# A change to a kernel

A Trainium2 kernel in Tile for eight cores. Each change is traced through the code before it is run; then its result is given, and at the end why.

## The inputs

From the reference program:

~~~python
kernel_name = 'mk_prb_d1_jaxref_r8_ab6775'
_drawn_inputs = setup_float32
def setup_float32(seed: int=0):
    np.random.seed(seed)
    _w = jnp.asarray
    def _L0_attn_setup():
        import jax, jax.numpy as jnp
        import numpy as np
        NUM_HEADS = 16
        PAD_ID = 0.0
        key = jax.random.key(0)
        ks = jax.random.split(key, 9)
        B, T, C = (2, 256, 128)
        x = jax.random.normal(ks[0], (B, T, C), dtype=jnp.float32)
        lim = (6.0 / (C + C)) ** 0.5
        def w(k):
            return jax.random.uniform(k, (C, C), dtype=jnp.float32, minval=-lim, maxval=lim)
        def b(k):
            return jax.random.uniform(k, (C,), dtype=jnp.float32)
        return {'x': x, 'wq_w': w(ks[1]), 'wq_b': b(ks[2]), 'wk_w': w(ks[3]), 'wk_b': b(ks[4]), 'wv_w': w(ks[5]), 'wv_b': b(ks[6]), 'wo_w': w(ks[7]), 'wo_b': b(ks[8])}
    _L0_attn_in = _L0_attn_setup()
    def _L0_ffn_setup():
        import jax, jax.numpy as jnp
        import numpy as np
        N_EXP = 8
        TOP_K = 2
        CAPACITY_FACTOR = 1.25
        key = jax.random.key(0)
        ks = jax.random.split(key, 5)
        B, T, D = (4, 128, 128)
        H = 4 * D
        E = N_EXP
        x = jax.random.normal(ks[0], (B, T, D), jnp.float32)
        gate_w = jax.random.normal(ks[1], (D, E), jnp.float32) * 0.02
        c_fc = jax.random.normal(ks[2], (E, D, H), jnp.float32) * 0.02
        fc_bias = jnp.zeros((E, 1, H), jnp.float32)
        c_proj = jax.random.normal(ks[3], (E, H, D), jnp.float32) * 0.02
        proj_bias = jnp.zeros((E, 1, D), jnp.float32)
        return dict(x=x, gate_w=gate_w, c_fc=c_fc, fc_bias=fc_bias, c_proj=c_proj, proj_bias=proj_bias)
    _L0_ffn_in = _L0_ffn_setup()
    _d = {'L0_attn_x': _L0_attn_in['x'], 'L0_attn_wq_w': _L0_attn_in['wq_w'], 'L0_attn_wq_b': _L0_attn_in['wq_b'], 'L0_attn_wk_w': _L0_attn_in['wk_w'], 'L0_attn_wk_b': _L0_attn_in['wk_b'], 'L0_attn_wv_w': _L0_attn_in['wv_w'], 'L0_attn_wv_b': _L0_attn_in['wv_b'], 'L0_attn_wo_w': _L0_attn_in['wo_w'], 'L0_attn_wo_b': _L0_attn_in['wo_b'], 'L0_ffn_gate_w': _L0_ffn_in['gate_w'], 'L0_ffn_c_fc': _L0_ffn_in['c_fc'], 'L0_ffn_fc_bias': _L0_ffn_in['fc_bias'], 'L0_ffn_c_proj': _L0_ffn_in['c_proj'], 'L0_ffn_proj_bias': _L0_ffn_in['proj_bias']}
    _x0 = _d['L0_attn_x']
    _d['L0_attn_x'] = jax.random.normal(jax.random.fold_in(jax.random.key(0), 1), (8, 512, 128), dtype=_x0.dtype)
    del _x0
    return _d
def setup_float32(seed=0):
    import zlib
    import numpy as np
    out = dict(_drawn_inputs(seed))
    spreads = {'L0_ffn_fc_bias': (0.0, 0.625), 'L0_ffn_proj_bias': (0.0, 0.1)}
    factors = {'L0_attn_wk_b': 8.0}
    for name, (base, spread) in spreads.items():
        noise = np.random.default_rng([zlib.crc32(name.encode()), seed]).standard_normal(out[name].shape)
        drawn = base * np.exp(spread * noise) if base else spread * noise
        out[name] = jnp.asarray(drawn.astype(out[name].dtype))
    for name, factor in factors.items():
        out[name] = (out[name] * factor).astype(out[name].dtype)
    return out
def setup_inputs():
    return {k: jnp.asarray(v).astype(jnp.bfloat16) for k, v in setup_float32(0).items()}
~~~

## The kernel

This version passes the check below.

~~~python
from contextlib import ExitStack
import numpy as np
import concourse.bass as bass
import concourse.tile as tile
from concourse import mybir
from concourse.libnrt import (
    PhysicalAddress,
    get_dma_mask_from_physical,
    logical_to_physical_core_id,
)
F32 = mybir.dt.float32
BF = mybir.dt.bfloat16
U32 = mybir.dt.uint32
F16 = mybir.dt.float16
ALU = mybir.AluOpType
ACTF = mybir.ActivationFunctionType
AX = mybir.AxisListType
ET = mybir.EngineType
GROUPS = [list(range(8))]
ALL = ("core_a", "core_b", "hbm")
C0 = 192
HC = C0 // 2
NS = 8 * C0
def input_shard_spec():
    return {"L0_attn_x": (ALL, None, None)}
def b3(ap, shape, pat, **kw):
    return ap.rearrange(pat, **kw).to_broadcast(shape)
def kernel(tc, ins, outs):
    nc = tc.nc
    x = ins["L0_attn_x"]
    out = outs[0]
    CAP = 1280.0
    SCALE = 8 ** -0.5
    LIM = (80.0 / SCALE) ** 2 / 128
    V_ = nc.vector
    G_ = nc.gpsimd
    A_ = nc.scalar
    T_ = nc.tensor
    lt = np.zeros((8, 8), np.float32)
    for p in range(8):
        lt[p, :p] = 1.0
    lt_dram = nc.inline_tensor(lt, name="lt_tab")
    yd = nc.dram_tensor("yd", [NS, 128], BF)
    with (
        tc.sbuf_pool(name="const", bufs=1) as cp,
        tc.sbuf_pool(name="work", bufs=1) as wp,
        tc.sbuf_pool(name="pp", bufs=5) as pp,
        tc.psum_pool(name="psS", bufs=2) as psS,
        tc.psum_pool(name="psV", bufs=1) as psV,
        tc.psum_pool(name="psM", bufs=1) as psM,
        tc.psum_pool(name="psG", bufs=2) as psG,
        tc.manual_schedule(),
        ExitStack() as stack,
    ):
        Y = wp.tile([HC, 16, 128], BF, name="Y")
        Yg = wp.tile([128, 2, 4, 128], BF, name="Yg")
        xgT = wp.tile([128, NS], BF, name="xgT")
        fin = [wp.tile([128, 256], BF, name=f"fin{h}") for h in range(2)]
        acc = wp.tile([128, 4, 128], F32, name="acc")
        NG = 13
        units = [("x", n) for n in range(NG)] + [("g", e) for e in range(8)] + [("x", n) for n in range(NG, 32)]
        live = {}
        hs = {}
        pvs = {}
        def pre_unit(u):
            if u >= len(units):
                return
            kind, n = units[u]
            S = psS.tile([128, 4, 256], F32, name="S", tag="S")
            live[u] = [S, None]
            if kind == "x":
                j, g, kt = n // 8, n % 8 // 4, n % 4
                for i in range(2):
                    if j < 2:
                        q_ = QM[:, :, 128 * j:128 * (j + 1)]
                    else:
                        q_ = QM[:, :, 256:512].rearrange("c i (b p) -> c i b p", p=128)[:, :, :, 64 * (j - 2):64 * (j - 1)]
                    T_.matmul(S[:, 2 * i:2 * i + 2, :].rearrange("p a b -> p (a b)"),
                              lhsT=KM[2 * g + i][:, 128 * kt:128 * (kt + 1)], rhs=q_, start=True, stop=True)
            else:
                for t in range(4):
                    T_.matmul(S[:, t, 0:C0], lhsT=W1[:, n, t:512:4], rhs=xgT[:, C0 * n:C0 * (n + 1)],
                              start=True, stop=True)
        def act_unit(u):
            kind, n = units[u]
            S = live[u][0]
            if kind == "x":
                P = pp.tile([128, 8, 128], BF, name="P", tag="P")
                A_.activation(P[:].rearrange("p h q -> p (h q)"), S[:].rearrange("p a b -> p (a b)"), ACTF.Exp,
                              scale=SCALE if n else sc0[:])
            else:
                P = pp.tile([128, 4, C0], BF, name="H", tag="H")
                A_.activation(P[:], S[:, :, 0:C0], ACTF.Gelu)
            live[u][1] = P
        def post_unit(u):
            kind, n = units[u]
            P = live.pop(u)[1]
            if kind == "x":
                j, g, kt = n // 8, n % 8 // 4, n % 4
                if n % 8 == 0:
                    pvs[j] = psV.tile([128, 16, 9], F32, name="pv", tag="pv")
                for i in range(8):
                    h = 8 * g + i
                    T_.matmul(pvs[j][:, h, :], lhsT=P[:, i, :], rhs=V[:, kt, h, :],
                              start=(n % 8 == 0 and i == 0), stop=(kt == 3), skip_group_check=True)
            else:
                hs[n] = P
        def y_half(q):
            n, hf = q // 2, q % 2
            if q % 4 == 0:
                pvs["y"] = psG.tile([HC, 4, 128], F32, name="y", tag="g")
            y = pvs["y"]
            for t in range(4):
                T_.matmul(y[:, q % 4, :], lhsT=hs[n][:, t, HC * hf:HC * (hf + 1)], rhs=W2[:, n, t, :],
                          start=(t == 0), stop=(t == 3))
            if q % 4 == 3:
                e2 = n // 2
                V_.tensor_tensor(Y[:, 4 * e2:4 * e2 + 4, :].rearrange("p (e f) d -> p e f d", f=2),
                                 y[:].rearrange("p (e f) d -> p e f d", f=2),
                                 b3(pb[0:HC, 2 * e2:2 * e2 + 2, :], [HC, 2, 2, 128], "p e (o d) -> p e o d", o=1), op=ALU.add)
                nc.sync.dma_start(out=yd[4 * HC * e2:4 * HC * (e2 + 1), :].rearrange("(c p) d -> p c d", p=HC),
                                  in_=Y[:, 4 * e2:4 * e2 + 4, :])
        ot = {}
        def fin1(j, half=2):
            pv = pvs[j]
            if half != 1:
                ot[j] = wp.tile([128, 16, 8], BF, name=f"o{j}")
            sl = [slice(0, 8), slice(8, 16), slice(0, 16)][half]
            n = sl.stop - sl.start
            rec = wp.tile([128, 16], F32, name=f"rec{j}{half}")
            V_.reciprocal(rec[:, sl], pv[:, sl, 8])
            V_.tensor_tensor(ot[j][:, sl, :], pv[:, sl, 0:8], b3(rec[:, sl], [128, n, 8], "p (h o) -> p h o", o=1), op=ALU.mult)
        def fin2(j):
            pso = psM.tile([128, 128], BF, name="pso", tag="m")
            T_.transpose(pso[:], ot[j][:].rearrange("p h d -> p (h d)"), ident[:])
            oT = wp.tile([128, 128], BF, name=f"oT{j}")
            V_.tensor_scalar(oT[:], pso[:], colsT[:, 1:2], None, op0=ALU.add)
            ot[j] = oT
        def fin3(j):
            psa = psM.tile([128, 256], F32, name="psa", tag="m")
            if j < 2:
                T_.matmul(psa[:, 0:128], lhsT=ot[j][:], rhs=WT[:, 3, :], start=True, stop=True)
                V_.scalar_tensor_tensor(acc[:, j, :], psa[:, 0:128], good[:], acc[:, j, :], op0=ALU.mult, op1=ALU.add)
            else:
                sl = slice(64 * (j - 2), 64 * (j - 1))
                for b in range(2):
                    T_.matmul(psa[sl, 128 * b:128 * (b + 1)], lhsT=ot[j][:, 64 * b:64 * (b + 1)], rhs=WT[:, 3, :],
                              start=True, stop=True)
                V_.scalar_tensor_tensor(fin[1][sl, :], psa[sl, :], good[sl, :], acc[sl, 2:4, :].rearrange("p j d -> p (j d)"),
                                        op0=ALU.mult, op1=ALU.add)
        eps = cp.tile([128, 1], F32, name="eps")
        V_.memset(eps[:], 1e-5)
        ones = cp.tile([128, 128], BF, name="ones")
        V_.memset(ones[:], 1.0)
        eps4 = cp.tile([128, 4], F32, name="eps4")
        V_.memset(eps4[:], 1e-5)
        mhalf = cp.tile([128, 4], F32, name="mhalf")
        V_.memset(mhalf[:], -0.5)
        scr = cp.tile([128, 1], F32, name="scr")
        A_.activation(scr[:], eps[:], ACTF.Exp)
        KM = [wp.tile([128, 512], BF, name=f"KM{r}") for r in range(4)]
        QM = wp.tile([128, 4, 512], BF, name="QM")
        V_.memset(KM[0][:], 0.0)
        V_.memset(KM[1][:], 0.0)
        outbuf = [cp.tile([128, 8, 256], BF, name=f"outbuf{h}") for h in range(2)]
        V_.memset(outbuf[0][:], 0.0)
        onesf = cp.tile([128, 128], F32, name="onesf")
        V_.memset(onesf[:], 1.0)
        good = cp.tile([128, 1], F32, name="good")
        V_.memset(good[:], 1.0)
        ident = cp.tile([128, 128], BF, name="ident")
        G_.memset(ident[:], 0.0)
        G_.affine_select(out=ident[:], in_=ident[:], compare_op=ALU.not_equal, fill=1.0, base=0,
                         pattern=[[-1, 128]], channel_multiplier=1)
        hm = cp.tile([128, 16], F32, name="hm")
        G_.memset(hm[:], 1.0)
        G_.affine_select(out=hm[:], in_=hm[:], compare_op=ALU.is_ge, fill=0.0, base=0,
                         pattern=[[-8, 16]], channel_multiplier=1)
        G_.affine_select(out=hm[:], in_=hm[:], compare_op=ALU.is_ge, fill=0.0, base=7,
                         pattern=[[8, 16]], channel_multiplier=-1)
        hm4 = cp.tile([128, 4], F32, name="hm4")
        V_.tensor_reduce(hm4[:], hm[:].rearrange("p (r i) -> p i r", i=4), axis=AX.X, op=ALU.add)
        hx = cp.tile([128, 4, 128], BF, name="hx")
        G_.tensor_copy(hx[:], b3(hm4[:], [128, 4, 128], "p (h o) -> p h o", o=1))
        X = cp.tile([128, 4, 128], BF, name="X")
        nc.sync.dma_start(out=X[:], in_=x[:, :, :].rearrange("a (p j) c -> p (a j) c", j=4))
        W4 = [cp.tile([128, 128], BF, name=f"W4{i}") for i in range(4)]
        colb = cp.tile([128, 2], BF, name="colb")
        gw = cp.tile([128, 8], BF, name="gw")
        nc.sync.dma_start(out=W4[0][:], in_=ins["L0_attn_wq_w"][:, :])
        nc.sync.dma_start(out=W4[1][:], in_=ins["L0_attn_wk_w"][:, :])
        nc.sync.dma_start(out=colb[:, 0:1], in_=ins["L0_attn_wq_b"][:].rearrange("(c o) -> c o", o=1))
        nc.sync.dma_start(out=W4[2][:], in_=ins["L0_attn_wv_w"][:, :])
        nc.sync.dma_start(out=gw[:], in_=ins["L0_ffn_gate_w"][:, :])
        nc.sync.dma_start(out=W4[3][:], in_=ins["L0_attn_wo_w"][:, :])
        nc.sync.dma_start(out=colb[:, 1:2], in_=ins["L0_attn_wv_b"][:].rearrange("(c o) -> c o", o=1))
        W1 = cp.tile([128, 8, 512], BF, name="W1")
        W1b = cp.tile([128, 8, 512], BF, name="W1b")
        nc.sync.dma_start(out=W1[127:128, :, :], in_=ins["L0_ffn_fc_bias"][:, :, :].rearrange("e o h -> o e h"))
        for h in range(2):
            sl = slice(4 * h, 4 * h + 4)
            nc.sync.dma_start(out=W1[0:127, sl, :], in_=ins["L0_ffn_c_fc"][sl, 0:127, :].rearrange("e d h -> d e h"))
            nc.sync.dma_start(out=W1b[0:127, sl, :],
                              in_=ins["L0_ffn_c_fc"][sl, 127:128, :].rearrange("e o h -> o e h").broadcast_to([127, 4, 512]))
        px = psS.tile([128, 2, 512], F32, name="px", tag="S")
        pst = psV.tile([128, 4, 128], BF, name="pst", tag="pv")
        pK = psG.tile([128, 512], F32, name="pK", tag="g")
        psw = psG.tile([128, 4, 128], BF, name="psw", tag="g")
        pA = psM.tile([128, 128], F32, name="pA", tag="m")
        st = wp.tile([128, 4, 6], F32, name="st")
        mv = wp.tile([128, 4, 2], F32, name="mv")
        rstd = wp.tile([128, 4], F32, name="rstd")
        ve = wp.tile([128, 4], F32, name="ve")
        xn = wp.tile([128, 4, 128], BF, name="xn")
        xT = wp.tile([128, 512], BF, name="xT")
        xnT = wp.tile([128, 512], BF, name="xnT")
        qT = wp.tile([128, 512], BF, name="qT")
        colsT = cp.tile([128, 2], F32, name="colsT")
        WT = cp.tile([128, 4, 128], BF, name="WT")
        S48 = [128, 4, 8]
        S248 = [128, 2, 4, 8]
        pre = wp.tile(S248, F32, name="pre")
        rsum = wp.tile([128, 16], F32, name="rsum")
        hmR = wp.tile([128, 16], BF, name="hmR")
        sq = wp.tile([128, 512], BF, name="sq")
        junk = wp.tile([128, 64], F32, name="junk")
        viol = wp.tile([128, 2], F32, name="viol")
        sc0 = wp.tile([128, 1], F32, name="sc0")
        ok0 = wp.tile([128, 1], F32, name="ok0")
        hm4s = wp.tile([128, 4], F32, name="hm4s")
        psg = px[:, 1, 0:40].rearrange("p (j e) -> p j e", e=8)
        def rpow(a, b):
            G_.tensor_tensor(ve[:, a:b], mv[:, a:b, 1], eps4[:, a:b], op=ALU.add)
            G_.tensor_tensor(rstd[:, a:b], ve[:, a:b], mhalf[:, a:b], op=ALU.pow)
        def warmup(n, o=pK):
            for _ in range(n):
                T_.matmul(o[:, 0:128], lhsT=ones[:], rhs=ones[:], start=True, stop=True)
        def qmask(i, a, b):
            V_.tensor_scalar(QM[:, i, a:b], qT[:, a:b], hm4s[:, i:i + 1], None, op0=ALU.mult)
        def kmask(r):
            G_.tensor_copy(KM[r][32 * r:32 * r + 32, :], kb[32 * r:32 * r + 32, :])
        def norm(j, eng=V_):
            eng.tensor_scalar(xn[:, j, :], X[:, j, :], mv[:, j, 0:1], rstd[:, j:j + 1],
                              op0=ALU.subtract, op1=ALU.mult)
            if j < 3:
                T_.transpose(pst[:, j, :], xn[:, j, :], ident[:])
        warmup(17)
        for j in range(4):
            T_.matmul(px[:, 0, 128 * j:128 * (j + 1)], lhsT=X[:, j, :], rhs=ident[:], start=True, stop=True)
        for i in range(2):
            T_.transpose(psw[:, i, :], W4[i][:], ident[:])
        warmup(8)
        V_.bn_stats(st[:, 0, :], X[:, 0, :])
        V_.bn_aggr(mv[:, 0, :], st[:, 0, :])
        rpow(0, 1)
        A_.copy(WT[:, 0:2, :], psw[:, 0:2, :])
        for j in range(1, 4):
            V_.bn_stats(st[:, j, :], X[:, j, :])
        for j in range(1, 4):
            V_.bn_aggr(mv[:, j, :], st[:, j, :])
        rpow(1, 4)
        T_.matmul(px[:, 1, 128:256], lhsT=WT[:, 1, :], rhs=WT[:, 1, :], start=True, stop=True)
        norm(0)
        T_.transpose(psw[:, 2, :], W4[2][:], ident[:])
        warmup(2)
        V_.tensor_copy(colsT[:, 0:1], colb[:, 0:1])
        V_.tensor_reduce(rsum[:], px[:, 1, 128:256].rearrange("p (h d) -> p h d", d=8), axis=AX.X, op=ALU.add,
                         apply_absolute_value=True)
        V_.tensor_copy(xnT[:, 0:128], pst[:, 0, :])
        T_.matmul(pK[:, 0:128], lhsT=WT[:, 1, :], rhs=xnT[:, 0:128], start=True, stop=True)
        T_.matmul(pA[:], lhsT=WT[:, 0, :], rhs=xnT[:, 0:128], start=True, stop=True)
        A_.copy(xT[:], px[:, 0, :])
        for j in range(4):
            T_.matmul(psg[:, j, :], lhsT=xT[:, 128 * j:128 * (j + 1)], rhs=gw[:], start=True, stop=True)
        T_.matmul(psg[:, 4, :], lhsT=ones[:], rhs=gw[:], start=True, stop=True)
        for r in range(2):
            A_.copy(KM[r][32 * r:32 * r + 32, 0:128], pK[32 * r:32 * r + 32, 0:128])
        A_.copy(WT[:, 2, :], psw[:, 2, :])
        V_.memset(pre[:, :, 0, :], 0.0)
        V_.tensor_tensor(hmR[:], rsum[:], hm[:], op=ALU.mult)
        norm(1)
        V_.tensor_scalar(qT[:, 0:128], pA[:], colsT[:, 0:1], None, op0=ALU.add)
        A_.activation(sq[:, 0:128], qT[:, 0:128], ACTF.Square)
        lgs = wp.tile([128, 5, 8], F32, name="lgs")
        A_.copy(lgs[:], psg[:])
        norm(2)
        norm(3, G_)
        T_.transpose(pst[:, 3, :], xn[:, 3, :], ident[:])
        V_.tensor_tensor(QM[:, :, 0:128], b3(qT[:, 0:128], [128, 4, 128], "p (o q) -> p o q", o=1), hx[:], op=ALU.mult)
        T_.matmul(px[:, 1, 64:80], lhsT=sq[:, 0:128], rhs=hmR[:], start=True, stop=True)
        V_.tensor_scalar(junk[:, 0:16], px[:, 1, 64:80], LIM, 0.0, op0=ALU.is_gt, op1=ALU.add, accum_out=viol[:, 0:1])
        pre_unit(0)
        T_.matmul(px[:, 1, 80:81], lhsT=onesf[:], rhs=viol[:, 0:1], start=True, stop=True)
        km = wp.tile([128, 4], F32, name="km")
        V = wp.tile([128, 4, 16, 9], BF, name="V")
        V_.tensor_copy(xnT[:, 128:512], pst[:, 1:4, :].rearrange("p a b -> p (a b)"))
        T_.matmul(pK[:, 128:512], lhsT=WT[:, 1, :], rhs=xnT[:, 128:512], start=True, stop=True)
        V_.tensor_tensor(km[:], X[:, :, 0], mv[:, :, 0], op=ALU.not_equal)
        V_.tensor_scalar(sc0[:], px[:, 1, 80:81], 0.5, SCALE, op0=ALU.is_lt, op1=ALU.mult)
        V_.tensor_scalar(ok0[:], px[:, 1, 80:81], 0.5, None, op0=ALU.is_lt)
        for r in range(2):
            V_.tensor_scalar(KM[r][32 * r:32 * r + 32, 128:256], pK[32 * r:32 * r + 32, 128:256],
                             ok0[32 * r:32 * r + 32, :], None, op0=ALU.mult)
        V_.tensor_copy(V[:, :, :, 8], b3(km[:], [128, 4, 16], "p (j o) -> p j o", o=1))
        warmup(5, pA)
        pre_unit(1)
        T_.transpose(psw[:, 3, :], W4[3][:], ident[:])
        kb = wp.tile([128, 512], BF, name="kb")
        V_.tensor_scalar(kb[:], pK[:], ok0[:], None, op0=ALU.mult)
        for r in range(2):
            V_.tensor_copy(KM[r][32 * r:32 * r + 32, 256:512], kb[32 * r:32 * r + 32, 256:512])
        V_.tensor_copy(WT[:, 3, :], psw[:, 3, :])
        lg = wp.tile(S48, F32, name="lg")
        V_.scalar_tensor_tensor(lg[:], mv[:, :, 0:1].to_broadcast(S48), -1.0, lgs[:, 4:5, :].to_broadcast(S48),
                                op0=ALU.mult, op1=ALU.mult)
        psv = psM.tile([128, 4, 128], F32, name="psv", tag="m")
        for j in range(4):
            T_.matmul(psv[:, j, :], lhsT=xnT[:, 128 * j:128 * (j + 1)], rhs=WT[:, 2, :], start=True, stop=True)
        def vcols():
            V_.tensor_scalar(V[:, 0, :, 0:8], psv[:, 0, :].rearrange("p (h d) -> p h d", d=8),
                             km[:, 0:1], None, op0=ALU.mult)
            V_.tensor_tensor(V[:, 1:4, :, 0:8], psv[:, 1:4, :].rearrange("p j (h d) -> p j h d", d=8),
                             b3(km[:, 1:4], [128, 3, 16, 8], "p (j h d) -> p j h d", h=1, d=1), op=ALU.mult)
        def route_q():
            psq = psG.tile([128, 384], F32, name="psq", tag="g")
            T_.matmul(psq[:], lhsT=WT[:, 0, :], rhs=xnT[:, 128:512], start=True, stop=True)
            V_.tensor_scalar(qT[:, 128:512], psq[:], colsT[:, 0:1], None, op0=ALU.add)
        upper = cp.tile([128, 128], BF, name="upper")
        G_.affine_select(out=upper[:], in_=ones[:], compare_op=ALU.is_gt, fill=0.0, base=0,
                         pattern=[[1, 128]], channel_multiplier=-1)
        iota8 = cp.tile([128, 8], F32, name="iota8")
        G_.iota(iota8[:], pattern=[[1, 8]], base=0, channel_multiplier=0, allow_small_or_imprecise_dtypes=True)
        rowno = cp.tile([128, C0], F16, name="rowno")
        G_.iota(rowno[:], pattern=[[1, C0]], base=1, channel_multiplier=0, allow_small_or_imprecise_dtypes=True)
        bo = cp.tile([128, 128], BF, name="bo")
        nc.sync.dma_start(out=bo[:], in_=ins["L0_attn_wo_b"][:].rearrange("(o c) -> o c", o=1).broadcast_to([128, 128]))
        W2 = cp.tile([128, 8, 4, 128], BF, name="W2")
        nc.sync.dma_start(out=W2[:], in_=ins["L0_ffn_c_proj"][:, :, :].rearrange("e (p t) d -> p e t d", t=4))
        pb = cp.tile([128, 8, 128], BF, name="pb")
        nc.sync.dma_start(out=pb[:], in_=ins["L0_ffn_proj_bias"][:, :, :].rearrange("e o d -> o e d").broadcast_to([128, 8, 128]))
        pid = nc.sync.partition_id()
        ltm = cp.tile([128, 8], F32, name="ltm")
        nc.sync.dma_start(out=ltm[:], in_=lt_dram[bass.ds(pid, 1), :].broadcast_to([128, 8]))
        m8 = wp.tile([128, 4, 8], F32, name="m8")
        i8 = wp.tile([128, 4, 8], U32, name="i8")
        i8f = wp.tile([128, 2, 4], F32, name="i8f")
        oh = wp.tile(S248, F32, name="oh")
        tot = wp.tile([128, 2, 8], BF, name="tot")
        lower = wp.tile([128, 2, 8], F32, name="lower")
        mine = wp.tile([1, 18], F32, name="mine")
        V_.memset(mine[:, 17:18], 0.0)
        slot = wp.tile([128, 2, 4], F32, name="slot")
        vk = wp.tile([128, 2, 4], F32, name="vk")
        gidx = wp.tile([128, 2, 4], U32, name="gidx")
        xs = wp.tile([128, 4, 128], BF, name="xs")
        G = wp.tile([128, 4, NS], BF, name="G")
        ohs = wp.tile(S48, F32, name="ohs")
        rsel = wp.tile(S48, F32, name="rsel")
        keep = wp.tile(S248, F32, name="keep")
        over = wp.tile([1, 8, 9], F32, name="over")
        nbad = wp.tile([1, 1], F32, name="nbad")
        bad = wp.tile([1, 1], U32, name="bad")
        every = wp.tile([1, 8, 18], F32, name="every")
        dl = wp.tile([128, 4], F32, name="dl")
        ed = wp.tile([128, 4], F32, name="ed")
        wk = wp.tile([128, 2, 4], F32, name="wk")
        wf = wp.tile([128, 2, 4], F32, name="wf")
        for r in (2, 3):
            G_.memset(KM[r][:], 0.0)
        def w1_bias(t):
            sl = slice(2 * t, 2 * t + 2)
            G_.tensor_tensor(W1[0:127, sl, :], W1[0:127, sl, :], W1b[0:127, sl, :], op=ALU.subtract)
        G_.tensor_copy(xs[:], xn[:])
        G_.memset(xs[:, :, 127:128], 1.0)
        kmask(2)
        kmask(3)
        w1_bias(0)
        w1_bias(1)
        G_.memset(outbuf[1][:], 0.0)
        w1_bias(2)
        w1_bias(3)
        def route_a():
            vcols()
            V_.tensor_tensor(lg[:], lg[:], lgs[:, 0:4, :], op=ALU.add)
            for j in range(4):
                V_.max(m8[:, j, :], lg[:, j, :])
            V_.tensor_tensor(dl[:], m8[:, :, 1], m8[:, :, 0], op=ALU.subtract)
            for j in range(4):
                V_.max_index(i8[:, j, :], m8[:, j, :], lg[:, j, :])
            V_.tensor_tensor(dl[:], dl[:], rstd[:], op=ALU.mult)
        def route_a2():
            V_.tensor_copy(i8f[:].rearrange("p k j -> p j k"), i8[:, :, 0:2])
            V_.tensor_tensor(sq[:, 128:320], qT[:, 128:320], qT[:, 128:320], op=ALU.mult)
            V_.tensor_tensor(oh[:], b3(iota8[:], S248, "p (a b e) -> p a b e", a=1, b=1),
                             b3(i8f[:], S248, "p k (j o) -> p k j o", o=1), op=ALU.is_equal)
            V_.tensor_tensor(sq[:, 320:512], qT[:, 320:512], qT[:, 320:512], op=ALU.mult)
            V_.tensor_copy(pre[:, :, 1, :], oh[:, :, 0, :])
            V_.tensor_tensor(pre[:, :, 2, :], oh[:, :, 0, :], oh[:, :, 1, :], op=ALU.add)
            V_.tensor_tensor(ohs[:], oh[:, 0], oh[:, 1], op=ALU.add)
            V_.tensor_tensor(pre[:, :, 3, :], pre[:, :, 2, :], oh[:, :, 2, :], op=ALU.add)
            V_.tensor_copy(colsT[:, 1:2], colb[:, 1:2])
            V_.tensor_tensor(tot[:], pre[:, :, 3, :], oh[:, :, 3, :], op=ALU.add)
        def route_b():
            psc = psM.tile([128, 2, 16], F32, name="psc", tag="m")
            pz = psG.tile([128, 64], F32, name="pz", tag="g")
            pvs["pz"] = pz
            for j in range(3):
                T_.matmul(pz[:, 16 * j:16 * (j + 1)], lhsT=sq[:, 128 * (j + 1):128 * (j + 2)], rhs=hmR[:], start=True, stop=True)
            T_.matmul(psc[:, 0, :], lhsT=upper[:], rhs=tot[:].rearrange("p k e -> p (k e)"), start=True, stop=True)
            T_.matmul(psc[:, 1, :], lhsT=ones[:], rhs=tot[:].rearrange("p k e -> p (k e)"), start=True, stop=True)
            V_.tensor_scalar(junk[:, 16:64], pz[:, 0:48], LIM, viol[:, 0:1], op0=ALU.is_gt, op1=ALU.add, accum_out=viol[:, 1:2])
            V_.tensor_copy(lower[:], psc[:, 0, :].rearrange("p (k e) -> p k e", k=2))
            V_.tensor_copy(mine[:].rearrange("p (k e) -> p k e", k=2)[:, :, 0:8], psc[0:1, 1, :].rearrange("p (k e) -> p k e", k=2))
            V_.tensor_tensor(pre[:], pre[:], b3(lower[:], S248, "p k (o e) -> p k o e", o=1), op=ALU.add)
            a48 = wp.tile(S48, F32, name="a48")
            V_.tensor_tensor(a48[:], pre[:, 0], pre[:, 1], op=ALU.add)
            V_.scalar_tensor_tensor(rsel[:], a48[:], 1.0, ohs[:], op0=ALU.add, op1=ALU.mult)
        def route_b2():
            pz = pvs["pz"]
            T_.matmul(pz[:, 48:49], lhsT=onesf[:], rhs=viol[:, 1:2], start=True, stop=True)
            V_.tensor_scalar(hm4s[:], pz[:, 48:49].to_broadcast([128, 4]), 0.5, None, op0=ALU.is_lt)
            V_.tensor_scalar(mine[:, 8:9], pz[0:1, 48:49], 1000.0, None, op0=ALU.mult)
            V_.tensor_tensor(hm4s[:], hm4s[:], hm4[:], op=ALU.mult)
            for i in range(4):
                qmask(i, 128, 256)
            hot(0, (0,))
        def route_c():
            tmp2 = wp.tile(S248, F32, name="tmp2")
            V_.tensor_tensor(tmp2[:], oh[:], b3(rsel[:], S248, "p (o j) e -> p o j e", o=1), op=ALU.mult)
            V_.tensor_reduce(vk[:], tmp2[:], axis=AX.X, op=ALU.add)
            V_.scalar_tensor_tensor(slot[:], i8f[:], float(C0), vk[:], op0=ALU.mult, op1=ALU.add)
            V_.tensor_scalar(vk[:], vk[:], float(C0), None, op0=ALU.is_le)
            V_.scalar_tensor_tensor(gidx[:], slot[:], 1.0, vk[:], op0=ALU.subtract, op1=ALU.mult)
        def hot(t, js=range(4)):
            for j in js:
                for e in (2 * t, 2 * t + 1):
                    V_.tensor_scalar(G[:, j, C0 * e:C0 * (e + 1)], rowno[:], rsel[:, j, e:e + 1], None, op0=ALU.is_equal)
        def moe_in(t, js):
            n = 2 * C0
            for j in js:
                if j == 0:
                    pvs["xg"] = psG.tile([128, n], F32, name=f"psxg{t}", tag="g")
                T_.matmul(pvs["xg"][:], lhsT=xs[:, j, :], rhs=G[:, j, n * t:n * (t + 1)], start=(j == 0), stop=(j == 3))
                if j == 3:
                    V_.tensor_copy(xgT[:, n * t:n * (t + 1)], pvs["xg"][:])
        def exchange(cc):
            inc = cc.remote_dma_broadcast_einops(every[:], mine[:], remote_sem=cc.sems[3], repeat="R p f -> S p R f")
            cc.wait_inc(cc.sems[3], inc, acquire=[every[:]])
            G_.tensor_tensor(acc[:], X[:], b3(bo[:], [128, 4, 128], "p (o c) -> p o c", o=1), op=ALU.add)
        def weights_a():
            A_.activation(ed[:], dl[:], ACTF.Exp)
        def weights_b():
            V_.tensor_scalar(wk[:, 1, :], ed[:], 1.0, None, op0=ALU.add)
            V_.reciprocal(wk[:, 0, :], wk[:, 1, :])
            V_.tensor_tensor(wk[:, 1, :], wk[:, 0, :], ed[:], op=ALU.mult)
            pse = psM.tile([128, 8, 18], F32, name="pse", tag="m")
            T_.matmul(pse[:].rearrange("p r e -> p (r e)"), lhsT=onesf[0:1, :], rhs=every[:].rearrange("p r e -> p (r e)"),
                      start=True, stop=True)
            cnt = wp.tile([128, 8, 18], F32, name="cnt")
            V_.tensor_tensor(cnt[:], pse[:], b3(ltm[:], [128, 8, 18], "p (r o) -> p r o", o=1), op=ALU.mult)
            base9 = wp.tile([128, 2, 9], F32, name="base")
            base = base9[:, :, 0:8]
            V_.tensor_reduce(base9[:].rearrange("p k e -> p (k e)"), cnt[:].rearrange("p r e -> p e r"), axis=AX.X, op=ALU.add)
            tot1 = wp.tile([128, 8], F32, name="tot1")
            V_.tensor_reduce(tot1[:], pse[:, :, 0:8].rearrange("p r e -> p e r"), axis=AX.X, op=ALU.add)
            V_.tensor_tensor(base9[:, 1, 0:8], base9[:, 1, 0:8], tot1[:], op=ALU.add)
            V_.tensor_tensor(keep[:], pre[:], b3(base, S248, "p k (o e) -> p k o e", o=1), op=ALU.add)
            V_.tensor_scalar(keep[:], keep[:], CAP, None, op0=ALU.is_lt)
            V_.tensor_tensor(keep[:], keep[:], oh[:], op=ALU.mult)
            V_.tensor_reduce(wf[:], keep[:], axis=AX.X, op=ALU.add)
            V_.tensor_tensor(wf[:], wf[:], wk[:], op=ALU.mult)
            V_.scalar_tensor_tensor(wf[:], wf[:], good[:], vk[:], op0=ALU.mult, op1=ALU.mult)
        def check():
            V_.tensor_tensor(over[:], every[:, :, 0:9], every[:, :, 9:18], op=ALU.add)
            V_.tensor_scalar(over[:], over[:], C0 + 0.5, 0.0, op0=ALU.is_gt, op1=ALU.add, accum_out=nbad[:])
            V_.tensor_scalar(bad[:], nbad[:], 0.5, None, op0=ALU.is_gt)
        def fallback():
            flag = nc.values_load(bad[0:1, 0:1], min_val=0, max_val=1)
            with tc.If(flag == 1, preferred_fallthrough_block=False):
                weights_b()
                wt = wp.tile(S48, F32, name="wt")
                for k in range(2):
                    V_.tensor_tensor(keep[:, k], keep[:, k], b3(wk[:, k, :], S48, "p (j o) -> p j o", o=1), op=ALU.mult)
                V_.tensor_tensor(wt[:], keep[:, 0], keep[:, 1], op=ALU.add)
                V_.memset(good[:], 0.0)
                V_.tensor_tensor(acc[:], X[:], b3(bo[:], [128, 4, 128], "p (o c) -> p o c", o=1), op=ALU.add)
                pen = wp.tile([128, 4], F32, name="pen")
                V_.tensor_scalar(pen[:], km[:], 1.0, 1e30, op0=ALU.subtract, op1=ALU.mult)
                D = wp.tile([128, 4, 128], BF, name="D")
                for j in range(4):
                    V_.tensor_scalar(D[:, j, :], ident[:], pen[:, j:j + 1], None, op0=ALU.mult)
                pT = psG.tile([128, 4, 128], BF, name="pT", tag="g")
                for j in range(4):
                    T_.transpose(pT[:, j, :], xs[:, j, :], ident[:])
                xsT = wp.tile([128, 512], BF, name="xsT")
                V_.tensor_copy(xsT[:], pT[:].rearrange("p j t -> p (j t)"))
                KS = wp.tile([128, 4, 512], BF, name="KS")
                QS = wp.tile([128, 4, 512], BF, name="QS")
                O = wp.tile([128, 4, 4, 4, 8], BF, name="OS")
                V5 = V[:].rearrange("p t (r i) d -> p t r i d", i=4)
                pk = psG.tile([128, 512], F32, name="pk", tag="g")
                T_.matmul(pk[:], lhsT=WT[:, 1, :], rhs=xnT[:], start=True, stop=True)
                pq = psG.tile([128, 512], F32, name="pq", tag="g")
                T_.matmul(pq[:], lhsT=WT[:, 0, :], rhs=xnT[:], start=True, stop=True)
                qb = wp.tile([128, 512], BF, name="qb")
                V_.tensor_scalar(qb[:], pq[:], colsT[:, 0:1], None, op0=ALU.add)
                V_.memset(KS[:], 0.0)
                for r in range(4):
                    V_.tensor_copy(KS[32 * r:32 * r + 32, r, :], pk[32 * r:32 * r + 32, :])
                    V_.tensor_scalar(QS[:, r, :], qb[:], hm4[:, r:r + 1], None, op0=ALU.mult)
                with tc.For_i(0, 4, 1) as r, tc.For_i(0, 4, 1) as j:
                    for i in range(4):
                        S = psG.tile([128, 512], F32, name="Sg", tag="g")
                        T_.matmul(S[:], lhsT=QS[:, i, bass.ds(j * 128, 128)], rhs=KS[:, bass.ds(r, 1), :].rearrange("p o k -> p (o k)"),
                                  start=True, stop=False)
                        T_.matmul(S[:], lhsT=ones[:], rhs=D[:].rearrange("p j t -> p (j t)"), start=False, stop=True)
                        m = wp.tile([128, 2], F32, name="ms")
                        den = wp.tile([128, 1], F32, name="dens")
                        V_.tensor_reduce(m[:, 0:1], S[:], axis=AX.X, op=ALU.max)
                        V_.tensor_scalar(m[:, 1:2], m[:, 0:1], -SCALE, None, op0=ALU.mult)
                        P = wp.tile([128, 512], BF, name="Ps")
                        A_.activation(P[:], S[:], ACTF.Exp, bias=m[:, 1:2], scale=SCALE, accum_out=den[:])
                        pP = psG.tile([128, 4, 128], BF, name="pP", tag="g")
                        for kt in range(4):
                            T_.transpose(pP[:, kt, :], P[:, 128 * kt:128 * (kt + 1)], ident[:])
                        PT = wp.tile([128, 4, 128], BF, name="PTs")
                        V_.tensor_copy(PT[:], pP[:])
                        po = psM.tile([128, 8], F32, name="po", tag="m")
                        for kt in range(4):
                            T_.matmul(po[:], lhsT=PT[:, kt, :], rhs=V5[:, kt, bass.ds(r, 1), i, 0:8].rearrange("p o d -> p (o d)"),
                                      start=(kt == 0), stop=(kt == 3))
                        V_.reciprocal(den[:], den[:])
                        V_.tensor_scalar(O[:, bass.ds(j, 1), bass.ds(r, 1), i, :].rearrange("p a b d -> p (a b d)"),
                                         po[:], den[:], None, op0=ALU.mult)
                for j in range(4):
                    pso = psM.tile([128, 128], BF, name="pso", tag="m")
                    T_.transpose(pso[:], O[:, j].rearrange("p r i d -> p (r i d)"), ident[:])
                    oT = wp.tile([128, 128], BF, name="oTs")
                    V_.tensor_scalar(oT[:], pso[:], colsT[:, 1:2], None, op0=ALU.add)
                    psa = psM.tile([128, 128], F32, name="psa", tag="m")
                    T_.matmul(psa[:], lhsT=oT[:], rhs=WT[:, 3, :], start=True, stop=True)
                    V_.tensor_tensor(acc[:, j, :], acc[:, j, :], psa[:], op=ALU.add)
                with tc.For_i(0, 8, 1) as e:
                    H = wp.tile([128, 4, 512], BF, name="Hs")
                    for t in range(4):
                        S = psG.tile([128, 512], F32, name="Sg", tag="g")
                        T_.matmul(S[:], lhsT=W1[:, bass.ds(e, 1), t:512:4].rearrange("p o h -> p (o h)"), rhs=xsT[:],
                                  start=True, stop=True)
                        A_.activation(H[:, t, :], S[:], ACTF.Gelu)
                    for j in range(4):
                        py = psG.tile([128, 128], F32, name="py", tag="g")
                        for t in range(4):
                            T_.matmul(py[:], lhsT=H[:, t, 128 * j:128 * (j + 1)],
                                      rhs=W2[:, bass.ds(e, 1), t, :].rearrange("p o d -> p (o d)"), start=(t == 0), stop=(t == 3))
                        yt = wp.tile([128, 128], F32, name="yt")
                        V_.tensor_tensor(yt[:], py[:], pb[:, bass.ds(e, 1), :].rearrange("p o d -> p (o d)"), op=ALU.add)
                        V_.scalar_tensor_tensor(acc[:, j, :], yt[:], wt[:, j, bass.ds(e, 1)], acc[:, j, :], op0=ALU.mult, op1=ALU.add)
        def gather():
            for j in range(4):
                for k in range(2):
                    G_.indirect_dma_start(Yg[:, k, j, :], None, yd[:, :],
                                          bass.IndirectOffsetOnAxis(gidx[:, k, j:j + 1], 0))
        def combine(j, last):
            V_.scalar_tensor_tensor(acc[:, j, :], Yg[:, 0, j, :], wf[:, 0, j:j + 1], acc[:, j, :], op0=ALU.mult, op1=ALU.add)
            o_ = fin[j // 2][:, 128 * (j % 2):128 * (j % 2 + 1)] if last else acc[:, j, :]
            V_.scalar_tensor_tensor(o_, Yg[:, 1, j, :], wf[:, 1, j:j + 1], acc[:, j, :], op0=ALU.mult, op1=ALU.add)
        def ship(h):
            b = min(h, 1)
            sl = [slice(0, 128), slice(0, 64), slice(64, 128)][h]
            for arm in tc.SwitchCoreId([ET.Pool], n=256):
                r = arm.logical % 8
                src = logical_to_physical_core_id(arm.logical, arm.node_id_4, trn_type="TRN2")
                dst = logical_to_physical_core_id(arm.logical - r, arm.node_id_4, trn_type="TRN2")
                pa = PhysicalAddress.from_phys(dst)
                cc.remote_dma(outbuf[b][sl, r, :], fin[b][sl, :], remote_sem=cc.sems[h], pid=pa.pnc,
                              routing_id=arm.pa.rid, dma_engine_mask=get_dma_mask_from_physical(src, dst))
                if r == 0:
                    n = 0
                    for rr in range(8):
                        s2 = logical_to_physical_core_id(arm.logical + rr, arm.node_id_4, trn_type="TRN2")
                        n += bin(get_dma_mask_from_physical(s2, dst)).count("1")
                    cc.wait_inc(cc.sems[h], n, acquire=[outbuf[b][sl, :, :]])
            ov = out[:, :, :].rearrange("r (p q) c -> p r (q c)", p=128)
            nc.sync.dma_start(out=ov[sl, :, 256 * b:256 * (b + 1)], in_=outbuf[b][sl, :, :])
        route_a()
        cc = stack.enter_context(tc.collective(replica_groups=GROUPS, sems=4,
                                               shared_outs=[every[:], outbuf[0][:], outbuf[1][:]]))
        xu = {n: u for u, (k, n) in enumerate(units) if k == "x"}
        gu = {n: u for u, (k, n) in enumerate(units) if k == "g"}
        hooks = {}
        def at(u, f, *a):
            hooks.setdefault(u, []).append((f, a))
        at(0, route_q)
        at(0, route_a2)
        at(3, route_b)
        at(4, route_b2)
        at(4, exchange, cc)
        at(4, hot, 0, (1, 2, 3))
        at(6, hot, 1, (0, 1))
        at(7, fin1, 0)
        at(7, moe_in, 0, (0,))
        at(8, hot, 1, (2, 3))
        at(8, moe_in, 0, (1,))
        at(9, moe_in, 0, (2, 3))
        at(9, hot, 2)
        at(10, moe_in, 1, (0, 1))
        at(11, moe_in, 1, (2, 3))
        at(11, hot, 3, (0, 1))
        at(12, moe_in, 2, range(4))
        at(12, hot, 3, (2, 3))
        at(14, moe_in, 3, (0, 1))
        at(15, moe_in, 3, (2, 3))
        at(15, lambda: [qmask(i, 256, 512) for i in range(4)])
        at(13, fin2, 0)
        at(14, fin3, 0)
        at(6, weights_a)
        at(gu[2], route_c)
        at(xu[15], fin1, 1)
        at(xu[15] + 2, fin2, 1)
        at(xu[15] + 3, fin3, 1)
        at(xu[23], fin1, 2)
        at(xu[23] + 2, fin2, 2)
        at(xu[15] + 4, weights_b)
        at(gu[5], check)
        last = len(units) - 1
        at(last - 5, combine, 0, True)
        at(last - 4, combine, 1, True)
        at(last - 4, ship, 0)
        at(last - 3, fin1, 3, 0)
        at(last - 3, combine, 2, False)
        at(last - 2, combine, 3, False)
        at(last - 2, fin3, 2)
        at(last - 1, ship, 1)
        q = 0
        for u, n in enumerate((0, 0, 1, 1, 2, 2, 2, 4, 2, 1, 1)):
            for _ in range(n):
                at(gu[0] + u, y_half, q)
                q += 1
        at(gu[7] + 3, gather)
        at(gu[7], fallback)
        for u in range(len(units)):
            act_unit(u)
            pre_unit(u + 2)
            post_unit(u)
            for f, a_ in hooks.get(u, []):
                f(*a_)
        fin1(3, 1)
        fin2(3)
        fin3(3)
        ship(2)
~~~

## The check

Each version is built for the chip and then run in the instruction-level simulator with its race detector on. The run must end, and the outputs must be finite and agree with the reference within bounds. A version can fail by a data race, a semaphore race, a deadlock, NaN or inf, wrong values, a read of memory that it has not written, or a refusal by the build. The simulator fills memory that was never written with NaN and refuses most reads of bytes that still belong to an earlier tile. Tile gives a tile its slot at its first write; tiles of one tag take their slots in the order in which the code first writes them, while other ready work may be reordered; a deadlock over slots is found when the kernel is built.

## Change 1, to the kernel above

~~~diff
--- before.py
+++ after.py
@@ -45,6 +45,7 @@
         tc.sbuf_pool(name="const", bufs=1) as cp,
         tc.sbuf_pool(name="work", bufs=1) as wp,
         tc.sbuf_pool(name="pp", bufs=5) as pp,
+        tc.sbuf_pool(name="hp", bufs=8) as hp,
         tc.psum_pool(name="psS", bufs=2) as psS,
         tc.psum_pool(name="psV", bufs=1) as psV,
         tc.psum_pool(name="psM", bufs=1) as psM,
@@ -89,7 +90,7 @@
                 A_.activation(P[:].rearrange("p h q -> p (h q)"), S[:].rearrange("p a b -> p (a b)"), ACTF.Exp,
                               scale=SCALE if n else sc0[:])
             else:
-                P = pp.tile([128, 4, C0], BF, name="H", tag="H")
+                P = hp.tile([128, 4, C0], BF, name="H", tag="H")
                 A_.activation(P[:], S[:, :, 0:C0], ACTF.Gelu)
             live[u][1] = P
         def post_unit(u):
@@ -178,6 +179,8 @@
                          pattern=[[-8, 16]], channel_multiplier=1)
         G_.affine_select(out=hm[:], in_=hm[:], compare_op=ALU.is_ge, fill=0.0, base=7,
                          pattern=[[8, 16]], channel_multiplier=-1)
+        G_.memset(outbuf[1][:, 0:4, :], 0.0)
+        V_.memset(outbuf[1][:, 4:8, :], 0.0)
         hm4 = cp.tile([128, 4], F32, name="hm4")
         V_.tensor_reduce(hm4[:], hm[:].rearrange("p (r i) -> p i r", i=4), axis=AX.X, op=ALU.add)
         hx = cp.tile([128, 4, 128], BF, name="hx")
@@ -237,8 +240,8 @@
                 T_.matmul(o[:, 0:128], lhsT=ones[:], rhs=ones[:], start=True, stop=True)
         def qmask(i, a, b):
             V_.tensor_scalar(QM[:, i, a:b], qT[:, a:b], hm4s[:, i:i + 1], None, op0=ALU.mult)
-        def kmask(r):
-            G_.tensor_copy(KM[r][32 * r:32 * r + 32, :], kb[32 * r:32 * r + 32, :])
+        def kmask(r, a, b):
+            G_.tensor_copy(KM[r][32 * r:32 * r + 32, a:b], kb[32 * r:32 * r + 32, a:b])
         def norm(j, eng=V_):
             eng.tensor_scalar(xn[:, j, :], X[:, j, :], mv[:, j, 0:1], rstd[:, j:j + 1],
                               op0=ALU.subtract, op1=ALU.mult)
@@ -298,27 +301,26 @@
         V_.tensor_tensor(km[:], X[:, :, 0], mv[:, :, 0], op=ALU.not_equal)
         V_.tensor_scalar(sc0[:], px[:, 1, 80:81], 0.5, SCALE, op0=ALU.is_lt, op1=ALU.mult)
         V_.tensor_scalar(ok0[:], px[:, 1, 80:81], 0.5, None, op0=ALU.is_lt)
-        for r in range(2):
-            V_.tensor_scalar(KM[r][32 * r:32 * r + 32, 128:256], pK[32 * r:32 * r + 32, 128:256],
-                             ok0[32 * r:32 * r + 32, :], None, op0=ALU.mult)
-        V_.tensor_copy(V[:, :, :, 8], b3(km[:], [128, 4, 16], "p (j o) -> p j o", o=1))
+        def kearly(c):
+            sl = slice(128 * c, 128 * c + 128)
+            for r in range(2):
+                V_.tensor_scalar(KM[r][32 * r:32 * r + 32, sl], pK[32 * r:32 * r + 32, sl], ok0[32 * r:32 * r + 32, :],
+                                 None, op0=ALU.mult)
+        kearly(1)
         warmup(5, pA)
         pre_unit(1)
         T_.transpose(psw[:, 3, :], W4[3][:], ident[:])
-        kb = wp.tile([128, 512], BF, name="kb")
-        V_.tensor_scalar(kb[:], pK[:], ok0[:], None, op0=ALU.mult)
-        for r in range(2):
-            V_.tensor_copy(KM[r][32 * r:32 * r + 32, 256:512], kb[32 * r:32 * r + 32, 256:512])
-        V_.tensor_copy(WT[:, 3, :], psw[:, 3, :])
-        lg = wp.tile(S48, F32, name="lg")
-        V_.scalar_tensor_tensor(lg[:], mv[:, :, 0:1].to_broadcast(S48), -1.0, lgs[:, 4:5, :].to_broadcast(S48),
-                                op0=ALU.mult, op1=ALU.mult)
+        kearly(2)
         psv = psM.tile([128, 4, 128], F32, name="psv", tag="m")
         for j in range(4):
             T_.matmul(psv[:, j, :], lhsT=xnT[:, 128 * j:128 * (j + 1)], rhs=WT[:, 2, :], start=True, stop=True)
+        V_.tensor_scalar(V[:, 0, :, 0:8], psv[:, 0, :].rearrange("p (h d) -> p h d", d=8),
+                         km[:, 0:1], None, op0=ALU.mult)
+        V_.tensor_copy(V[:, :, :, 8], b3(km[:], [128, 4, 16], "p (j o) -> p j o", o=1))
+        kearly(3)
+        kb = wp.tile([128, 512], BF, name="kb")
+        V_.tensor_scalar(kb[:], pK[:], ok0[:], None, op0=ALU.mult)
         def vcols():
-            V_.tensor_scalar(V[:, 0, :, 0:8], psv[:, 0, :].rearrange("p (h d) -> p h d", d=8),
-                             km[:, 0:1], None, op0=ALU.mult)
             V_.tensor_tensor(V[:, 1:4, :, 0:8], psv[:, 1:4, :].rearrange("p j (h d) -> p j h d", d=8),
                              b3(km[:, 1:4], [128, 3, 16, 8], "p (j h d) -> p j h d", h=1, d=1), op=ALU.mult)
         def route_q():
@@ -341,6 +343,7 @@
         pid = nc.sync.partition_id()
         ltm = cp.tile([128, 8], F32, name="ltm")
         nc.sync.dma_start(out=ltm[:], in_=lt_dram[bass.ds(pid, 1), :].broadcast_to([128, 8]))
+        lg = wp.tile(S48, F32, name="lg")
         m8 = wp.tile([128, 4, 8], F32, name="m8")
         i8 = wp.tile([128, 4, 8], U32, name="i8")
         i8f = wp.tile([128, 2, 4], F32, name="i8f")
@@ -372,15 +375,16 @@
             G_.tensor_tensor(W1[0:127, sl, :], W1[0:127, sl, :], W1b[0:127, sl, :], op=ALU.subtract)
         G_.tensor_copy(xs[:], xn[:])
         G_.memset(xs[:, :, 127:128], 1.0)
-        kmask(2)
-        kmask(3)
+        for a, b in ((0, 128), (128, 512)):
+            for r in (2, 3):
+                kmask(r, a, b)
         w1_bias(0)
         w1_bias(1)
-        G_.memset(outbuf[1][:], 0.0)
-        w1_bias(2)
-        w1_bias(3)
         def route_a():
             vcols()
+            V_.tensor_copy(WT[:, 3, :], psw[:, 3, :])
+            V_.scalar_tensor_tensor(lg[:], mv[:, :, 0:1].to_broadcast(S48), -1.0, lgs[:, 4:5, :].to_broadcast(S48),
+                                    op0=ALU.mult, op1=ALU.mult)
             V_.tensor_tensor(lg[:], lg[:], lgs[:, 0:4, :], op=ALU.add)
             for j in range(4):
                 V_.max(m8[:, j, :], lg[:, j, :])
@@ -431,10 +435,10 @@
             V_.scalar_tensor_tensor(slot[:], i8f[:], float(C0), vk[:], op0=ALU.mult, op1=ALU.add)
             V_.tensor_scalar(vk[:], vk[:], float(C0), None, op0=ALU.is_le)
             V_.scalar_tensor_tensor(gidx[:], slot[:], 1.0, vk[:], op0=ALU.subtract, op1=ALU.mult)
-        def hot(t, js=range(4)):
+        def hot(t, js=range(4), eng=V_):
             for j in js:
                 for e in (2 * t, 2 * t + 1):
-                    V_.tensor_scalar(G[:, j, C0 * e:C0 * (e + 1)], rowno[:], rsel[:, j, e:e + 1], None, op0=ALU.is_equal)
+                    eng.tensor_scalar(G[:, j, C0 * e:C0 * (e + 1)], rowno[:], rsel[:, j, e:e + 1], None, op0=ALU.is_equal)
         def moe_in(t, js):
             n = 2 * C0
             for j in js:
@@ -445,6 +449,9 @@
                     V_.tensor_copy(xgT[:, n * t:n * (t + 1)], pvs["xg"][:])
         def exchange(cc):
             inc = cc.remote_dma_broadcast_einops(every[:], mine[:], remote_sem=cc.sems[3], repeat="R p f -> S p R f")
+            w1_bias(2)
+            hot(3, eng=G_)
+            w1_bias(3)
             cc.wait_inc(cc.sems[3], inc, acquire=[every[:]])
             G_.tensor_tensor(acc[:], X[:], b3(bo[:], [128, 4, 128], "p (o c) -> p o c", o=1), op=ALU.add)
         def weights_a():
@@ -605,9 +612,7 @@
         at(9, hot, 2)
         at(10, moe_in, 1, (0, 1))
         at(11, moe_in, 1, (2, 3))
-        at(11, hot, 3, (0, 1))
         at(12, moe_in, 2, range(4))
-        at(12, hot, 3, (2, 3))
         at(14, moe_in, 3, (0, 1))
         at(15, moe_in, 3, (2, 3))
         at(15, lambda: [qmask(i, 256, 512) for i in range(4)])
@@ -621,7 +626,7 @@
         at(xu[23], fin1, 2)
         at(xu[23] + 2, fin2, 2)
         at(xu[15] + 4, weights_b)
-        at(gu[5], check)
+        at(gu[2], check)
         last = len(units) - 1
         at(last - 5, combine, 0, True)
         at(last - 4, combine, 1, True)
@@ -632,7 +637,7 @@
         at(last - 2, fin3, 2)
         at(last - 1, ship, 1)
         q = 0
-        for u, n in enumerate((0, 0, 1, 1, 2, 2, 2, 4, 2, 1, 1)):
+        for u, n in enumerate((0, 0, 1, 1, 2, 2, 2, 4, 2, 2)):
             for _ in range(n):
                 at(gu[0] + u, y_half, q)
                 q += 1
~~~

### Trace

**Step 1. The hunks, in order.**
- New SBUF pool `hp`, bufs=8, and tag "H" moves from `pp` (bufs=5) to `hp`.
- `outbuf[1]` is zeroed early in two halves, 0:4 on GpSimd and 4:8 on Vector. The later whole memset goes.
- `kmask(r, a, b)` takes columns.
- `kearly(c)` fills KM[0] and KM[1] in 128-column pieces straight from `pK`, for c = 1, 2, 3. `kb` is written later. The column-8 copy of `V` and the first V block move, the latter out of `vcols`.
- The WT[:, 3] copy and the first write of `lg` move into `route_a`. The tile `lg` is named later.
- `kmask` runs as four calls. `w1_bias(2)`, `hot(3)` on GpSimd and `w1_bias(3)` go between the remote broadcast and `wait_inc`.
- `hot` gains `eng`, and the two Vector `hot(3)` hooks go.
- `check` moves from gu[5] to gu[2].
- The last y_half counts 1, 1 become 2.

**Step 2. Pool `hp`.** One H tile is 4*192*2 = 1536 bytes per partition. Eight take 12288 where five took 7680, so growth is 4608. Does the total come near 208 KiB? The large tiles are G 12288; W1, W1b and W2 8192 each; outbuf 8192; P 10240; KM, QM, Y, KS, QS and Hs about 4096 each; the rest are 3072 or less. That is roughly 120 to 130 KiB, far from the limit. With eight slots and eight g units, no H tile waits for a release, so this pool cannot close a slot cycle.

**Step 3. Zeroing `outbuf[1]`.** Halves 0:4 and 4:8 of the middle dim cover all 8 ranks x 256 columns. Both memsets stand after the `outbuf` list and before `tc.collective(... shared_outs=[every[:], outbuf[0][:], outbuf[1][:]])`. Could a peer's `remote_dma` land before the Vector half is zeroed? `outbuf[0]` is likewise zeroed on Vector, and both halves belong to a tile named in `shared_outs` at entry. The entry code itself is not printed. In the printed order, every local write precedes the entry and the sends come some 35 units later.

**Step 4. KM[0] and KM[1].** Columns 0:128 come from the Scalar copies. `kearly(1)` writes 128:256, `kearly(2)` 256:384, `kearly(3)` 384:512: no gap. Readers: `pre_unit(0)` has kt=0 and reads 0:128; `pre_unit(1)` has kt=1, emitted after `kearly(1)`; `pre_unit(2)` and `pre_unit(3)` run inside the loop, after `kearly(3)`. `ok0` is written just before `kearly(1)`. For r=1 the output, the `pK` operand and the scalar all start at partition 32, and each reads one PSUM tensor, which is legal on Vector. Values equal the former bf16(pK*ok0).

**Step 5. `kb` and GpSimd `kmask`.** `kb` is written whole before the `kmask` calls. GpSimd reads SBUF `kb`, never `pK`. KM[2] and KM[3] get the memset first, then (0,128) and (128,512) for both r: 512 columns in all. Does a `kmask` piece overtake the memset on another core? Partitions 64:96 and 96:128 belong to the same Q7 cores in both instructions, and Tile adds its dependency. The first reader is unit 4, whose `pre_unit` is emitted at u=2.

**Step 6. PSUM slots.** Banks: psS 2x2, psV 1, psM 1, psG 2, total 8, unchanged. Tag "g" has `pK`, `psw`, then `psq` (u=0) and `pz` (u=3). `psq` needs the release of `pK`, whose last reader is the `kb` write, emitted earlier. `pz` needs `psw`, whose last reader is now the WT[:, 3] copy in `route_a`, called before the loop. Tag "m": `psv` follows `pA`, whose last use is `warmup(5, pA)`. `psc` at u=3 follows `psv`, last read in `vcols`, also in `route_a`. No released reader stands behind the tile that waits for it.

Tensor writes psv[:, 1:4] while Vector reads psv[:, 0]: would they collide in the bank? All four matmuls are emitted before the read, and Tile orders same-bank pairs of two engines, so the read follows the fourth.

**Step 7. `V`, `lg` and WT.** V[:, 0, :, 0:8] is written after `psv`, with `km` already computed; `vcols` writes 1:4; column 8 is copied for all j. The first reader is `post_unit(0)`, after all three. `lg` is first written by the `scalar_tensor_tensor` from `mv` and `lgs`; the add of lgs[:, 0:4] comes next, then `V_.max`. WT[:, 3] is first read in `fin3(0)` at u=14. Nothing reads unwritten bytes.

**Step 8. GpSimd `hot(3)`.** `exchange` is a hook at u=4. `rsel` is final in `route_b` at u=3, and `rowno` comes from the GpSimd iota. e = 6 and 7 give columns 1152:1344 and 1344:1536; `moe_in(3)` reads 384*3 = 1152 to 1536. With j over range(4), eight instructions cover everything the removed hooks covered. `G` gets its first write in `route_b2`, earlier in the same hook list. Vector's later `hot(0)`, `hot(1)` and `hot(2)` touch 0:1152, which is disjoint.

Is the operand form legal? It is fp16 in SBUF, fp32 [128,1] scalar, bf16 output. `norm(3, G_)` uses a GpSimd `tensor_scalar` with pointer scalars. For `is_equal` there, the Trainium skill does not say. Integers up to 192 are exact in fp16 and fp32, so the comparison gives 0 or 1.

**Step 9. Work between send and wait.** Queue order is broadcast, w1_bias(2), eight `hot`, w1_bias(3), wait on sems[3]. Can the wait hang? Each core's send stands before its own wait. The interposed work needs only the local W1 and W1b loads, `rsel` and `rowno`, none of which depends on a peer or on `every`. Nothing increments sems[3] anew and nothing rewrites `mine`. The `inc` value is the one returned by the same call.

**Step 10. W1 for experts 4 to 7.** w1_bias(2) covers 4:6 and w1_bias(3) covers 6:8, emitted at u=4. Expert 4 is unit 17, its `pre_unit` emitted at u=15; expert 7 is unit 20, emitted at u=18. Tile sees write before read. Row 127 stays with the bias DMA, as the slice 0:127 leaves it alone.

**Step 11. `check` at u=15.** It reads all of `every`, acquired at the u=4 `wait_inc`. `bad` is read by `values_load` at u=20. Column 8 plus column 17 is the flag plus the memset zero, and column 17 was set before the send. `route_c` runs first at the same hook and shares no tile. Vector may stall for peers here, but every peer's send depends only on work of u=4 or earlier, so no cycle forms.

**Step 12. y_half by hand.** 0+0+1+1+2+2+2+4+2+2 = 16. u=15: q0 (n=0). u=17: q2, q3 (n=1, posted at 14). u=20: q8 to q11 (n=4, 5, posted at 17 and 18), then `fallback`, with the third `y` tile complete. u=21: q12, q13 (n=6, posted at 19). u=22: q14, q15 (n=7, posted at 20), then the last write of `yd`. `gather` at u=23 follows that write, and Tile waits for the DMA's completion. All 16 chunks are present.

**Step 13. Weighing.** No fault was found. The riskiest new access is `hot(3, eng=G_)`: `moe_in(3)` reads at u=14 what GpSimd writes. It is closed by emission at u=4 after `rsel` is final, and by the exact cover 1152:1536. What remains open is the legality of `is_equal` in a GpSimd `tensor_scalar` and the unprinted collective entry. The forecast is that the version passes.

Verdict before the run: it passes the check (chance of passing: 88 in 100).

### Result

The version passed the check.

## Why change 1 passed

A near version deadlocked:

~~~text
concourse.bass_interp.DeadlockException: Deadlock detected!
Tile pT_837 (needed by I-805, BassTileConditionalBlock from kernel.py::485) is waiting for a slot of tag 'g' of pool 'psG' (bufs=2); only 1 of that tag's slots is held (by y_778), but this control-flow block can't start until as many are free as its body uses.
If the tiles on a line above must be live at the same time, raise bufs= for their tag or give some of them another tag.
Core 0, ins I-1064, InstActivation from kernel.py::90 deadlocked waiting for instruction I-805, BassTileConditionalBlock from kernel.py::485 to start in instruction I-1064
[cut]
~~~

From that version to this one:

~~~diff
--- before.py
+++ after.py
@@ -180,4 +180,6 @@
         G_.affine_select(out=hm[:], in_=hm[:], compare_op=ALU.is_ge, fill=0.0, base=7,
                          pattern=[[8, 16]], channel_multiplier=-1)
+        G_.memset(outbuf[1][:, 0:4, :], 0.0)
+        V_.memset(outbuf[1][:, 4:8, :], 0.0)
         hm4 = cp.tile([128, 4], F32, name="hm4")
         V_.tensor_reduce(hm4[:], hm[:].rearrange("p (r i) -> p i r", i=4), axis=AX.X, op=ALU.add)
@@ -379,5 +381,4 @@
         w1_bias(0)
         w1_bias(1)
-        w1_bias(2)
         def route_a():
             vcols()
@@ -449,9 +450,9 @@
         def exchange(cc):
             inc = cc.remote_dma_broadcast_einops(every[:], mine[:], remote_sem=cc.sems[3], repeat="R p f -> S p R f")
+            w1_bias(2)
             hot(3, eng=G_)
             w1_bias(3)
             cc.wait_inc(cc.sems[3], inc, acquire=[every[:]])
             G_.tensor_tensor(acc[:], X[:], b3(bo[:], [128, 4, 128], "p (o c) -> p o c", o=1), op=ALU.add)
-            G_.memset(outbuf[1][:], 0.0)
         def weights_a():
             A_.activation(ed[:], dl[:], ACTF.Exp)
@@ -637,5 +638,5 @@
         at(last - 1, ship, 1)
         q = 0
-        for u, n in enumerate((0, 0, 1, 1, 1, 1, 2, 5, 3, 2)):
+        for u, n in enumerate((0, 0, 1, 1, 2, 2, 2, 4, 2, 2)):
             for _ in range(n):
                 at(gu[0] + u, y_half, q)
~~~

The tightest place is the `psG` pool, with tag "g" and bufs=2. `fallback` is a `tc.If` whose body uses both slots, and the near version's message states the rule: the "control-flow block can't start until as many are free as its body uses". A `y` tile spans four y_half calls and is freed only after the `q % 4 == 3` evacuation, so no `y` may be open when `fallback` is emitted at gu[7] = 20.

The line that keeps this is `enumerate((0, 0, 1, 1, 2, 2, 2, 4, 2, 2))`. Through its eighth entry it gives 12 calls, q0 to q11, which is three complete tiles. The y hooks of u=20 are registered before `fallback`.

The near version's `(0, 0, 1, 1, 1, 1, 2, 5, 3, 2)` gives 11 there. q8 to q10 are issued and q11 falls in u=21, behind the block. That `y` keeps its slot, as "is held (by y_778)" reports, and the block, whose body first needs `pT_837`, never finds both slots free.

The replaced tuple `(0, 0, 1, 1, 2, 2, 2, 4, 2, 1, 1)` also reaches 12 at gu[7]; the change alters only its tail. The message does not bear on the memset and `w1_bias` moves.

On a chip. No chip run of this version is shown, and a pass in the simulator leaves that open.

The trace in hindsight. Step 12 decided it: "then `fallback`, with the third `y` tile complete". Its count of 12 is right, but it never says that the block needs both "g" slots, and step 6 follows that tag only to `pz`.

Step 5 is false: "belong to the same Q7 cores in both instructions". Counted from the operand's start, the KM memset puts partitions 64:96 on cores 4 and 5 and the copy starting at 64 puts them on cores 0 and 1; for 96:128 it is 6 and 7 against 0 and 1.

Step 9 is false: "Queue order is broadcast, ..., wait on sems[3]". `wait_inc` by default only declares the count and holds no engine; later accesses of `every` wait.

The pass settles step 8's doubt about GpSimd `is_equal` for this build and simulator, and step 3's unprinted collective entry for the simulator only.

To carry over. When a change redistributes work that fills a multi-call PSUM tile around a `tc.If`, sum the calls issued before the block. Check that no tile used only outside the body, of a tag whose every slot the body uses, is still open there.
